# A change to a kernel

A Trainium2 kernel in raw Bass. Each change is traced through the code before it is run; then its result is given, and at the end why.

## The inputs

From the reference program:

~~~python
kernel_name = 'mk_recurrent_d2_jaxref_r8_56ee85'
~~~

The reference program's inputs, by name, type and shape:

~~~text
L0_attn_x: float32 [4, 1024, 128]
L0_attn_Wq: float32 [128, 128]
L0_attn_Wk: float32 [128, 128]
L0_attn_Wv: float32 [128, 128]
L0_attn_Wproj: float32 [128, 128]
L0_attn_lq1: float32 [8]
L0_attn_lk1: float32 [8]
L0_attn_lq2: float32 [8]
L0_attn_lk2: float32 [8]
L0_ffn_w_gate: float32 [352, 128]
L0_ffn_w_up: float32 [352, 128]
L0_ffn_w_down: float32 [128, 352]
L1_attn_Wq: float32 [128, 128]
L1_attn_Wk: float32 [128, 128]
L1_attn_Wv: float32 [128, 128]
L1_attn_Wo: float32 [128, 128]
L1_attn_norm_const: float32 [1, 16, 1, 1]
L1_ffn_wg: float32 [8, 128]
L1_ffn_w1: float32 [8, 256, 128]
L1_ffn_w3: float32 [8, 256, 128]
L1_ffn_w2: float32 [8, 128, 256]
~~~

## The kernel

This version passes the check below. Parts that the changes do not touch are left out, as marked.

~~~python
import math
from contextlib import ExitStack, contextmanager
import numpy as np
import concourse.bass as bass
from concourse import mybir
F32 = mybir.dt.float32
F16 = mybir.dt.float16
U32 = mybir.dt.uint32
ALU = mybir.AluOpType
ACT = mybir.ActivationFunctionType
AX = mybir.AxisListType
ds = bass.ds
P = 128
BATCH, T, C = 4, 1024, 128
# ... lines 15 to 32 left out
SETS, SET = 2, BATCH // 2
SLOTS = (SET * 2 * T + EXPERTS * (P - 1)) // P
ROW = C + 1
# ... lines 36 to 54 left out
def once(eng, sem, count):
    if not (isinstance(count, int) and count <= 0):
        eng.wait_ge(sem, count)
@contextmanager
def phase(nc, label):
    sems = []
    with ExitStack() as ctx:
        def sb(name, cols, dt=F32):
            return ctx.enter_context(nc.sbuf_tensor(f"{label}_{name}", [P, cols], dt))[:, :]
        def bank(name, banks=1, dt=F32):
            return ctx.enter_context(nc.psum_tensor(f"{label}_{name}", [P, banks * (512 if dt == F32 else 1024)], dt))[:, :]
        def sem(name):
            sems.append(nc.alloc_semaphore(name=f"{label}_{name}"))
# ... lines 68 to 71 left out
def load_x(eng, io, m, b, start=0, end=KB):
    src = io["L0_attn_x"].rearrange("b (t p) c -> b p t c", p=P)[b]
    dst = m.x[:, b * T:(b + 1) * T].rearrange("p (t c) -> p t c", c=C)
    return eng.dma_start(dst[:, start:end], src[:, start:end])
def project_phase(nc, io, m):
    with phase(nc, "project") as (sb, bank, sem), ExitStack() as ctx:
# ... lines 78 to 103 left out
        for gu in range(2):
            jobs.append([(fp4_ratio[0:r, (3 * gu + i) * P:(3 * gu + i + 1) * P], r, P) for i, (_, r) in enumerate(ICH)])
# ... lines 106 to 119 left out
        qk_psum = qkv4[:, :, 0:2 * C].rearrange("p t (h d) -> p t h d", d=HD)
        part = [[x.rearrange("p (h s d) -> p h s d", s=4, d=HD) for x in pair] for pair in parts]
# ... lines 122 to 127 left out
        def run(eng, body, after=lambda u: None):
# ... lines 129 to 141 left out
        def _(dve):
            def body(a, b, c, d):
# ... lines 144 to 150 left out
                if a:
                    g, odd = a
                    once(dve, normed, g)
# ... lines 154 to 166 left out
                if c:
                    g, odd = c
                    dve.wait_ge(turned, g + 1)
                    once(dve, k_low, g)
# ... lines 171 to 177 left out
                if a:
# ... lines 179 to 182 left out
                    once(dve, xn_saved[odd], (g - odd) * 8)
                    once(dve, x_turned, g - 1)
# ... lines 185 to 215 left out
            def keep_weights(j):
# ... lines 217 to 219 left out
                else:
                    for i, (_, r) in enumerate(ICH):
                        ins = nc.vector.tensor_copy(m.down_w[0:r, i * P:(i + 1) * P], ps_w[0:r, i * P:(i + 1) * P])
                ins.then_inc(w_kept, 1)
            def after(u):
                if u == -2:
                    centre_values()
                    dve.wait_ge(ident_made, 1)
                    nc.vector.tensor_copy(m.ident16, m.ident).then_inc(ident_made, 1)
# ... lines 229 to 243 left out
        def _(sp):
# ... lines 245 to 264 left out
        def _(pool):
# ... lines 266 to 274 left out
            nc.gpsimd.memset(m.ident, 0.0).then_inc(const_made, 1)
            nc.gpsimd.memset(m.block_mask, 1.0).then_inc(const_made, 1)
            pool.wait_ge(const_made, 2)
            nc.gpsimd.affine_select(out=m.ident, in_=m.ident, compare_op=ALU.not_equal, fill=1.0, base=0,
# ... lines 279 to 287 left out
        def _(act):
# ... lines 289 to 294 left out
            def body(a, b, c, d):
# ... lines 296 to 300 left out
                if b:
                    g, odd = b
                    for h in range(2):
                        act.wait_ge(qkv_made[h], g + 1)
                        tiles = slice(h * GT // 2, (h + 1) * GT // 2)
                        nc.scalar.activation(sq.rearrange("p (t c) -> p t c", t=GT)[:, tiles], qkv4[:, tiles, 0:2 * C],
                                             ACT.Square).then_inc(squared, 1)
                        dst = m.v[:, ds((g - odd) * (T // 2), T)].rearrange("p (w t d) -> p t w d", w=PAIRS, d=C // PAIRS)
                        nc.scalar.activation(dst[:, odd * GT + h * GT // 2:odd * GT + (h + 1) * GT // 2],
                                             qkv4[:, tiles, 2 * C:3 * C].rearrange("p t (w d) -> p t w d", d=C // PAIRS),
# ... lines 311 to 338 left out
        def _(pe):
            def turn_quads(group, quads):
                g, odd = group
                for q in quads:
                    if q >= 2:
                        pe.wait_ge(qk_kept[q - 2], g + 1)
                    else:
                        once(pe, qk_kept[q + 2], g)
# ... lines 347 to 351 left out
            def body(a, b, c, d):
                if b:
# ... lines 354 to 357 left out
                    for h in range(2):
                        once(pe, half_normed[h], g)
                        once(pe, v_kept[h], g)
                        for j in range(h * GT // 2, (h + 1) * GT // 2):
                            ins = nc.tensor.matmul(qkv4[:, j, 0:3 * C], xn_t[odd][:, j * P:(j + 1) * P],
                                                   m.att_w[:, 0:3 * C], start=True, stop=True)
# ... lines 364 to 371 left out
                if a:
                    g, odd = a
                    pe.wait_ge(normed, g + 1)
                    once(pe, xt_kept, g)
                    for j in range(GT):
                        ins = nc.tensor.transpose(ps_xt[:, j * P:(j + 1) * P], xn[odd][:, j * P:(j + 1) * P], m.ident)
# ... lines 378 to 380 left out
            def after(u):
# ... lines 382 to 385 left out
                once(pe, w_kept, j)
                at = 0
                for src, rows, cols in jobs[j]:
                    ins = nc.tensor.transpose(ps_w[0:cols, at:at + rows], src, m.ident[0:rows, 0:rows])
# ... lines 390 to 431 left out
def attention_phase(nc, io, m):
    with phase(nc, "attend") as (sb, bank, sem), ExitStack() as ctx:
# ... lines 434 to 463 left out
        s_made, exp_made = ([[sem(f"{n}{k}_{p}") for p in range(2)] for k in range(NU)] for n in ("s_made", "exp_made"))
# ... lines 465 to 505 left out
        def _(sp):
# ... lines 507 to 520 left out
        def _(pool):
# ... lines 522 to 529 left out
            def mask(it, k):
                slot, u = divmod(k, NU)
                for pair in range(2):
                    pool.wait_ge(exp_made[u][pair], 2 * it + slot + 1)
                    pool.sem_inc(mask_go, 1)
                    for _, _, at, _ in UNITS[u][1]:
# ... lines 536 to 539 left out
            def square_heads(it):
                once(pool, head_var_made, it)
# ... lines 542 to 544 left out
            def quad(it, slot, last=False, heads_of=None):
                for u, (qc, segs) in enumerate(UNITS):
                    k = slot * NU + u
                    if u == 3 and not last:
                        once(pool, pv_made[NU - 1], 2 * it + slot)
# ... lines 550 to 573 left out
        def _(act):
            def exp(it, k, pair):
# ... lines 576 to 579 left out
                else:
                    once(act, pv_made[NU + u - PROBS // 2], 2 * it + slot)
# ... lines 582 to 602 left out
        def _(dve):
# ... lines 604 to 619 left out
            def place(it, n):
# ... lines 621 to 626 left out
                if n == 1:
                    dve.wait_ge(x_turned, it + 1)
                    once(dve, up_made, 4 * it)
# ... lines 630 to 679 left out
        def _(pe):
            def wait_free(it, *use):
# ... lines 682 to 688 left out
                elif user[0] == "gate":
                    once(pe, h_made, 4 * it + user[1] + 1)
                else:
                    once(pe, exp_made[user[1] % NU][user[2]], 2 * it + user[1] // NU + 1)
            def turn_x(it):
# ... lines 694 to 699 left out
                for i in range(GT):
                    ins = nc.tensor.transpose(dst[:, i * P:(i + 1) * P], xq[:, i * P:(i + 1) * P], m.ident)
# ... lines 702 to 715 left out
            def values(it, k):
# ... lines 717 to 720 left out
                if segs[0][0] == 0:
                    if qc >= 1:
                        pe.wait_ge(o_kept[qc - 1], 2 * it + slot + 1)
                    else:
                        once(pe, o_kept[NQC - 1], 2 * it + slot)
# ... lines 726 to 743 left out
            def turn_hidden(it, i):
                pe.wait_ge(hq_made, 4 * it + i + 1)
                once(pe, g_made, 4 * it + i)
                for c, (s, r) in enumerate(ICH):
                    ins = nc.tensor.transpose(ps_f[0:r, c * P:(c + 1) * P], hq[:, s:s + r], m.ident)
# ... lines 749 to 782 left out
def scatter_rows(pool, m, rows, scattered):
    for t, c in rows:
        g, j = divmod(t, SET * T // P)
        pool.indirect_dma_start(m.slots, bass.IndirectOffsetOnAxis(m.slot_index[g][c][:, j:j + 1], 0),
                                m.rows[c][:, t * ROW:(t + 1) * ROW], None).then_inc(scattered, 16)
def linear_phase(nc, io, m):
    with phase(nc, "linear") as (sb, bank, sem), ExitStack() as ctx:
        TB = T // P
        HT = 2
        PARTS = TB // HT
# ... lines 793 to 801 left out
        qk_sq = sb("qk_square", HT * 2 * C)
        qk = sb("qk1", TB * 2 * C)
# ... lines 804 to 806 left out
        LG, SG, TS = TB * EXPERTS, SET * TB * EXPERTS, SET * TB
# ... lines 808 to 811 left out
        before, earlier = sb("tokens_before", P), sb("experts_before", EXPERTS * EXPERTS)
# ... lines 813 to 819 left out
        after = sb("next_expert", BODIES, U32)
        slot1, slot2 = sb("slot1", TS), sb("slot2", TS)
        ps_f, ps_b, ps_c = bank("ps_f", 2), bank("ps_b", 2), bank("ps_c", 4)
# ... lines 823 to 835 left out
        qkv_made, qk_squared, v_kept, nsum_made, nroot_made, nrec_made, qk_normed = (
            [sem(f"{n}{i}") for i in range(PARTS)] for n in (
                "qkv_made", "qk_squared", "v_kept", "nsum_made", "nroot_made", "nrec_made", "qk_normed"))
        kv_made, kv_masked, kvo_made, kvo_kept = (sem(n) for n in ("kv_made", "kv_masked", "kvo_made", "kvo_kept"))
        q_turned, qt_kept, s_made, s_kept = (sem(n) for n in ("q_turned", "qt_kept", "s_made", "s_kept"))
# ... lines 841 to 844 left out
        c4 = ps_c.rearrange("p (t c) -> p t c", c=512)
        qk_tile = qk.rearrange("p (t c) -> p t c", c=2 * C)
        batch = lambda x, u: x[:, u * T:(u + 1) * T]
        of_set = lambda x, u: x[:, u % SET * LG:(u % SET + 1) * LG]
        row = lambda c, t: m.rows[c][:, t * ROW:(t + 1) * ROW]
        token = lambda t: m.rows[0][:, t * ROW:t * ROW + C]
# ... lines 851 to 853 left out
        def bank_pair(part):
            return c4[:, (part % 2) * HT:(part % 2 + 1) * HT]
# ... lines 856 to 863 left out
        def _(sp):
# ... lines 865 to 868 left out
            for u in range(BATCH):
                for h in range(2):
                    sp.wait_ge(normed[h], u + 1)
                once(sp, row_copied, 16 * u)
                sp.dma_start(rows[1][:, u * TB:(u + 1) * TB, 0:C],
                             rows[0][:, u * TB:(u + 1) * TB, 0:C]).then_inc(row_copied, 16)
# ... lines 875 to 881 left out
        def _(dve):
# ... lines 883 to 886 left out
            def turn_heads(u):
                dve.wait_ge(head_normed, u + 1)
                once(dve, proj_made, u)
# ... lines 890 to 904 left out
            def norm_terms(u):
                dve.wait_ge(sdev_made, u + 1)
                once(dve, normed[1], u)
# ... lines 908 to 935 left out
            def norm_qk(u, part):
# ... lines 937 to 939 left out
                if part == 0:
                    once(dve, q_turned, u)
                dve.wait_ge(v_kept[part], u + 1)
                dst = qk_tile[:, part * HT:(part + 1) * HT].rearrange("p t (h d) -> p t h d", d=HD)
                nc.vector.scalar_tensor_tensor(out=dst, in0=bcast(nrec.rearrange("p (t h) -> p t h", t=HT), 3, HD), scalar=1e12,
                                               in1=bank_pair(part)[:, :, 0:2 * C].rearrange("p t (h d) -> p t h d", d=HD),
                                               op0=ALU.min, op1=ALU.mult).then_inc(qk_normed[part], 1)
            def mask_kv(u):
                dve.wait_ge(kv_made, u + 1)
                nc.vector.tensor_tensor(kv, ps_b[:, 0:P], m.block_mask, ALU.mult).then_inc(kv_masked, 1)
            def place_pairs(g):
                dve.wait_ge(rank_made, g + 1)
                then(nc.vector.tensor_scalar(n_tiles, ps_b[:, 512 + SG:512 + SG + EXPERTS], P / 2 - 0.5, 1.0 / P, ALU.add, ALU.mult), g, 12)
# ... lines 953 to 957 left out
                then(nc.vector.scalar_tensor_tensor(out=grid(place), in0=bcast(first, 1, TS), scalar=float(P),
                                                    in1=grid(ps_b[:, 512:512 + SG]), op0=ALU.mult, op1=ALU.add), g, 16)
# ... lines 960 to 1005 left out
            def turn(u, heads=True, tokens=True, result=True):
# ... lines 1007 to 1027 left out
                if u % SET == SET - 1:
                    place_pairs(u // SET)
# ... lines 1030 to 1034 left out
        def _(pool):
# ... lines 1036 to 1038 left out
            def scatter(n, end):
                pool.wait_ge(row_copied, 16 * SET)
# ... lines 1041 to 1043 left out
            for c in range(2):
                nc.gpsimd.iota(m.rows[c].bitcast(U32).rearrange("p (t c) -> p t c", c=ROW)[:, :, C], pattern=[[2 * P, TILES]],
# ... lines 1046 to 1060 left out
            def turn(u, heads=True, tokens=True, result=True):
                if tokens:
                    add_x(u + 1)
                if heads:
                    normalise_heads(u + 2)
                if u == SET - 1:
                    scatter(0, NOW)
                if u == SET:
                    scatter(NOW, 2 * TS)
            normalise_heads(1)
            add_x(0)
            pool.wait_ge(row_marked, 2)
            run(pool, turn)
            pool.wait_ge(row_copied, 16 * BATCH)
            pool.wait_ge(index_made, SETS)
            pool.sem_inc(scatter_go, 1)
            scatter_rows(pool, m, [(t, c) for t in range(TS, TS + SOON) for c in range(2)], soon_scattered)
            pool.wait_ge(scattered, 16 * 2 * TS)
            pool.wait_ge(soon_scattered, 16 * 2 * SOON)
        @block.scalar
        def _(act):
            def dev(u):
                act.wait_ge(mom_made, u + 1)
                nc.scalar.activation(sdev, moments.rearrange("p (t k) -> p t k", k=2)[:, :, 1], ACT.Sqrt,
                                     bias=m.eps_ln[:, 0:1]).then_inc(sdev_made, 1)
            def norm(u):
                act.wait_ge(shift_made, u + 1)
                for h in range(2):
                    for j in half(h):
                        ins = nc.scalar.activation(token(u * TB + j), m.x[:, u * T + j * P:u * T + (j + 1) * P], ACT.Identity,
                                                   bias=shift[:, j:j + 1], scale=rstd[:, j:j + 1])
                    ins.then_inc(normed[h], 1)
            def keep_x(u, h):
                cols = slice(h * T // 2, (h + 1) * T // 2)
                act.wait_ge(x_turned[h], u + 1)
                nc.scalar.activation(xt[:, cols], ps_f[:, cols], ACT.Copy).then_inc(xt_kept[h], 1)
            def square_qk(u, part):
                act.wait_ge(qkv_made[part], u + 1)
                if part >= 1:
                    act.wait_ge(nsum_made[part - 1], u + 1)
                else:
                    once(act, nsum_made[PARTS - 1], u)
                nc.scalar.activation(qk_sq.rearrange("p (t c) -> p t c", t=HT), bank_pair(part)[:, :, 0:2 * C],
                                     ACT.Square).then_inc(qk_squared[part], 1)
                nc.scalar.activation(v[:, part * HT * P:(part + 1) * HT * P].rearrange("p (t c) -> p t c", t=HT),
                                     bank_pair(part)[:, :, 2 * C:3 * C], ACT.Copy).then_inc(v_kept[part], 1)
            def root_qk(u, part):
                act.wait_ge(nsum_made[part], u + 1)
                nc.scalar.activation(nroot, nsum, ACT.Sqrt).then_inc(nroot_made[part], 1)
            def keep_kvo(u):
                act.wait_ge(kvo_made, u + 1)
                nc.scalar.activation(kvo, ps_b[:, P:2 * P], ACT.Copy).then_inc(kvo_kept, 1)
            def keep_q(u):
                act.wait_ge(q_turned, u + 1)
                nc.scalar.activation(q_t, ps_b, ACT.Copy).then_inc(qt_kept, 1)
            def keep_s(u):
                act.wait_ge(s_made, u + 1)
                nc.scalar.activation(batch(m.s1, u), ps_b, ACT.Copy).then_inc(s_kept, 1)
            nc.scalar.activation(hdev, m.head_var, ACT.Sqrt, bias=m.eps_head[:, 0:1],
                                 scale=1.0 / (2 * HD * (1.0 - LAMBDA_INIT) ** 2)).then_inc(hdev_made, 1)
            dev(0), norm(0), keep_x(0, 0), keep_x(0, 1), square_qk(0, 0), root_qk(0, 0)
            def turn(u, heads=True, tokens=True, result=True):
                square_qk(u, 1)
                root_qk(u, 1)
                if result:
                    keep_s(u - 1)
                square_qk(u, 2)
                root_qk(u, 2)
                if tokens:
                    dev(u + 1)
                square_qk(u, 3)
                if tokens:
                    norm(u + 1)
                    keep_x(u + 1, 0)
                root_qk(u, 3)
                if tokens:
                    keep_x(u + 1, 1)
                    square_qk(u + 1, 0)
                keep_kvo(u)
                if tokens:
                    root_qk(u + 1, 0)
                keep_q(u)
            run(act, turn)
# ... lines 1144 to 1149 stand in the diff
                for j in range(TB):
                    ins = nc.tensor.matmul(ps_f[:, j * P:(j + 1) * P], y_t[:, j * P:(j + 1) * P], m.att_w[:, 3 * P:4 * P],
                                           start=True, stop=True)
# ... lines 1153 to 1158 stand in the diff
                    ins.then_inc(x_turned[h], 1)
            def route_logits(u):
# ... lines 1161 to 1166 stand in the diff
                                               start=True, stop=True)
# ... lines 1168 to 1173 stand in the diff
                for j in range(HT):
                    tile = part * HT + j
                    ins = nc.tensor.matmul(bank_pair(part)[:, j, 0:3 * C], xt[:, tile * P:(tile + 1) * P], m.att_w[:, 4 * P:7 * P],
                                           start=True, stop=True)
                ins.then_inc(qkv_made[part], 1)
            def count_ranks(g):
                pe.wait_ge(hot_made, SET * (g + 1))
                pe.wait_ge(s_kept, SET * (g + 1) - 1)
                rank = ps_b[:, 512:512 + SG + EXPERTS]
                nc.tensor.matmul(rank, before16, hot, start=True, stop=False)
                for j in range(1, TS + 1):
                    ins = nc.tensor.matmul(rank[:, j * EXPERTS:SG + EXPERTS], ones16, hot[:, 0:SG + EXPERTS - j * EXPERTS],
# ... lines 1186 to 1191 stand in the diff
                    once(pe, s_kept, u)
                for j in range(part * HT, (part + 1) * HT):
                    ins = nc.tensor.matmul(ps_b[:, 0:P], v[:, j * P:(j + 1) * P], qk_tile[:, j, C:2 * C],
                                           start=j == 0, stop=j == TB - 1)
# ... lines 1196 to 1201 stand in the diff
                for j in range(TB):
# ... lines 1203 to 1208 stand in the diff
                pe.wait_ge(qt_kept, u + 1)
# ... lines 1210 to 1217 stand in the diff
                if tokens:
                    project(u + 1)
                project_qkv(u, 1)
                if result:
                    attend(u - 1)
                project_qkv(u, 2)
                if u % SET == SET - 1:
                    count_ranks(u // SET)
                project_qkv(u, 3)
                for part in range(PARTS - 1):
                    multiply_kv(u, part)
                if tokens:
                    turn_x(u + 1)
                    route_logits(u + 1)
                multiply_kv(u, PARTS - 1)
                if tokens:
                    project_qkv(u + 1, 0)
                multiply_kvo(u)
                turn_q(u)
            run(pe, turn)
            attend(BATCH - 1)
def expert_phase(nc, io, out, m):
    with phase(nc, "expert") as (sb, bank, sem), ExitStack() as ctx:
        SB = BODY
        TT = 4
        HANDS = SET * T // P // TT
        READY = -(-SLOTS // SB) + 1
        EARLY = 5
        gap_exp, w_1, w_2 = sb("gap_exp", TILES), sb("weight1", TILES), sb("weight2", TILES)
        x_in = m.x_pairs
        x_t = [sb(f"x_t{i}", P) for i in range(3)]
        th, silu = [sb(f"tanh{i}", EI) for i in range(3)], [sb(f"silu{i}", EI) for i in range(3)]
        act_e, act_t = [sb(f"hidden{i}", EI) for i in range(3)], [sb(f"hidden_t{i}", EI) for i in range(2)]
        y_out = [sb(f"y_out{i}", TRIO * P) for i in range(2)]
        goal, spare = sb("goal", SETS * SLOTS, U32), sb("spare_row", BODY, U32)
        goal_now = [sb(f"goal_now{i}", TRIO, U32) for i in range(2)]
        y_in = [sb(f"y_in{k}", 2 * TT * P) for k in range(HANDS)]
        y_sum, ty, res = ([sb(f"{n}{k}", TT * P) for k in range(HANDS)] for n in ("y_sum", "y_tanh", "result"))
        ps_h = [bank(f"ps_h{i}") for i in range(3)]
        ps_x, ps_a = ([bank(f"{n}{i}") for i in range(2)] for n in ("ps_x", "ps_a"))
        ps_y = bank("ps_y")
        weigh, rows_scattered, spare_made = sem("weigh"), sem("rows_scattered"), sem("spare_made")
        x_loaded = [sem(f"x_loaded{i}") for i in range(2)]
        x_turned, xt_kept, h_made, th_made, silu_made, a_made, a_turned, at_kept, y_made, y_kept = (
            [sem(f"{n}{i}") for i in range(SB)] for n in (
                "x_turned", "xt_kept", "h_made", "th_made", "silu_made", "a_made", "a_turned", "at_kept", "y_made", "y_kept"))
        goal_kept, goal_set, y_sent = ([sem(f"{n}{i}") for i in range(2)] for n in ("goal_kept", "goal_set", "y_sent"))
        y_loaded, weighed1, weighed2, summed, ty_made, gated, scaled, res_made, stored = (
            [sem(f"{n}{k}") for k in range(HANDS)] for n in (
                "y_loaded", "weighed1_", "weighed2_", "summed", "ty_made", "gated", "scaled", "res_made", "stored"))
        send_go = sem("send_go")
        y_v = m.outputs[SPARE:SPARE + 2 * BATCH * T].rearrange("(n p) c -> p n c", p=P)
        out_v = out.rearrange("b (t p) c -> p (b t) c", p=P)
        by_tile = lambda x: x.rearrange("p (t c) -> p t c", c=C)
        x_tile = lambda s: x_in[s // TRIO][:, s % TRIO * ROW:s % TRIO * ROW + C]
        choice = lambda k, w: y_in[k].rearrange("p (t w c) -> p t w c", w=2, c=C)[:, :, w]
        FIRST_SENT = (-(-SLOTS // TRIO) + 1) // 2, -(-SLOTS // TRIO) // 2
        def first_tile(k, n):
            return TT * n if k == 0 else TT * (HANDS + k)
        def tiles_of(x, k, n):
            return x[:, ds(first_tile(k, n), TT)]
        def run(eng, pairs, rest):
            pairs(0, first=True)
            with eng.Fori(1, READY) as b:
                pairs(b)
            with eng.Fori(READY, READY + HANDS) as b:
                pairs(b, tok=b - READY)
            for b in range(READY + HANDS, BODIES):
                pairs(b, last=b == BODIES - 1)
            rest(BODIES - 1)
        last_hands = [(k, HANDS if k == 0 else 0) for k in range(HANDS)]
        block = ctx.enter_context(nc.Block())
        @block.sync
        def _(sp):
            def load_next(b, wait_rows=False):
                for i in range(2):
                    sp.wait_ge(x_turned[TRIO * i + TRIO - 1], b + 1)
                    sp.wait_ge(goal_kept[i], b + 1)
                    if wait_rows and i == SLOTS // TRIO % 2:
                        sp.wait_ge(rows_scattered, 16 * 2 * (SET * T // P - SOON))
                    load_tiles(sp, m, b + 1, i).then_inc(x_loaded[i], 16)
            def load_y(k, n):
                once(sp, summed[k], n)
                sp.dma_start(by_tile(y_in[k]), y_v[:, ds(2 * first_tile(k, n), 2 * TT)]).then_inc(y_loaded[k], 16)
            def store(k, n):
                sp.wait_ge(res_made[k], n + 1)
                sp.dma_start(out_v[:, ds(first_tile(k, n), TT)], by_tile(res[k])).then_inc(stored[k], 16)
            SECOND = SLOTS // SB
            load_next(0)
            with sp.Fori(1, SECOND - 1) as b:
                load_next(b)
            load_next(SECOND - 1, wait_rows=True)
            for b in range(SECOND, READY):
                load_next(b)
            for i in range(2):
                sp.wait_ge(y_sent[i], 16 * TRIO * FIRST_SENT[i])
            load_y(0, 0)
# ... lines 1315 to 1337 left out
        def _(pool):
            def send(b, i):
                pool.wait_ge(goal_kept[i], b + 1)
                once(pool, y_sent[i], 16 * TRIO * b)
# ... lines 1342 to 1349 left out
            def weigh_first(k, n):
                pool.wait_ge(weigh, 4)
                pool.wait_ge(y_loaded[k], 16 * n + 16)
                nc.gpsimd.tensor_tensor(choice(k, 0), choice(k, 0), bcast(tiles_of(w_1, k, n), 2, C), ALU.mult).then_inc(weighed1[k], 1)
# ... lines 1354 to 1357 left out
            later = [(t, c) for t in range(SET * T // P + SOON, TILES) for c in range(2)]
# ... lines 1359 to 1379 left out
        def _(dve):
# ... lines 1381 to 1387 left out
            def keep_goal(b, i):
                once(dve, x_loaded[i], 16 * b)
                nc.vector.tensor_tensor(goal[:, ds(BODY * b + TRIO * i, TRIO)],
                                        x_in[i].bitcast(U32).rearrange("p (j c) -> p j c", c=ROW)[:, :, C],
                                        spare[:, TRIO * i:TRIO * (i + 1)], ALU.max).then_inc(goal_kept[i], 1)
            def keep_y(b, s):
                dve.wait_ge(y_made[s], b + 1)
                if s % TRIO == 0:
                    once(dve, y_sent[s // TRIO], 16 * TRIO * b)
                nc.vector.tensor_copy(y_out[s // TRIO][:, s % TRIO * P:(s % TRIO + 1) * P], ps_y[:, 0:P]).then_inc(y_kept[s], 1)
            def weigh_second(k, n):
                dve.wait_ge(y_loaded[k], 16 * n + 16)
                nc.vector.tensor_tensor(choice(k, 1), choice(k, 1), bcast(tiles_of(w_2, k, n), 2, C), ALU.mult).then_inc(weighed2[k], 1)
# ... lines 1401 to 1404 left out
            def finish(k, n):
# ... lines 1406 to 1409 left out
                once(dve, stored[k], 16 * n)
# ... lines 1411 to 1446 left out
        def _(act):
# ... lines 1448 to 1489 left out
        def _(pe):
            def turn_x(b, s):
                if s % TRIO == 0:
                    once(pe, x_loaded[s // TRIO], 16 * b)
                if s >= 2:
                    pe.wait_ge(xt_kept[s - 2], b + 1)
                else:
                    once(pe, xt_kept[SB + s - 2], b)
                nc.tensor.transpose(ps_x[s % 2][:, 0:P], x_tile(s), m.ident).then_inc(x_turned[s], 1)
            def up(b, s, expert):
# ... lines 1500 to 1502 left out
                else:
                    once(pe, a_made[SB + s - 3], b)
                nc.tensor.matmul(ps_h[s % 3], x_t[s % 3], m.w13[:, ds(expert * (2 * EI), 2 * EI)], start=True,
                                 stop=True).then_inc(h_made[s], 1)
            def turn_a(b, s):
# ... lines 1508 to 1510 left out
                else:
                    once(pe, at_kept[SB + s - 2], b)
                for c in range(2):
                    ins = nc.tensor.transpose(ps_a[s % 2][:, c * P:(c + 1) * P], act_e[s % 3][:, c * P:(c + 1) * P], m.ident)
                ins.then_inc(a_turned[s], 1)
            def down(b, s, expert):
# ... lines 1517 to 1519 left out
                else:
                    once(pe, y_kept[SB - 1], b)
# ... lines 1522 to 1561 left out
def build(nc, io, out):
    with ExitStack() as ctx:
# ... lines 1564 to 1567 left out
        m.outputs = nc.dram_tensor("expert_outputs", (SPARE + 2 * BATCH * T, C), F32, kind="Internal").ap()
# ... lines 1569 to 1571 left out
        m.ident, m.block_mask = sb("ident", P), sb("block_mask", P)
# ... lines 1573 to 1586 left out
        m.slot_index = [[sb(f"slot_index{g}_{c}", SET * T // P, U32) for c in range(2)] for g in range(SETS)]
# ... lines 1588 to 1600 left out
def laid_out(given):
    subs = [given[n].reshape(PAIRS, QUADS, 2, HD, C).transpose(0, 2, 1, 3, 4).reshape(C, C).T
            for n in ("L0_attn_Wq", "L0_attn_Wk")]
    proj = given["L0_attn_Wproj"].T.reshape(PAIRS, QUADS, 2 * HD, C).transpose(1, 0, 2, 3).reshape(C, C)
    att = [*subs, given["L0_attn_Wv"].T, proj, *(given[n].T for n in ("L1_attn_Wq", "L1_attn_Wk", "L1_attn_Wv", "L1_attn_Wo"))]
    up = np.concatenate([given["L1_ffn_w1"], given["L1_ffn_w3"]], axis=1)
    down = given["L1_ffn_w2"].reshape(EXPERTS, C, EI // P, P)
    return {"att_w_laid": np.concatenate(att, axis=1), "w13_laid": up.transpose(2, 0, 1).reshape(C, EXPERTS * 2 * EI),
            "w2_laid": down.transpose(3, 0, 2, 1).reshape(P, EXPERTS * EI), "wg_laid": given["L1_ffn_wg"].T}
def kernel(**inputs):
# ... lines 1611 to 1623 left out
    out = nc.dram_tensor("out", (BATCH, T, C), F32, kind="ExternalOutput").ap()
    build(nc, io, out)
    return run_bass_kernel_spmd(nc, [arrays], core_ids=[0]).results[0]["out"]
~~~

## The check

Each version is built for the chip and then run in the instruction-level simulator with its race detector on. The run must end, and the outputs must be finite and agree with the reference within bounds. A version can fail by a data race, a semaphore race, a deadlock, NaN or inf, wrong values, a read of memory that it has not written, or a refusal by the build. The simulator fills memory that was never written with NaN and refuses most reads of bytes that still belong to an earlier tile. The race detector takes semaphore waits and drains, with what follows from them, as order. Queue order serves between TensorE's matmuls and transposes, except in the row-tile case below; on another engine it does not order a compute instruction's write after an earlier compute instruction's read, whatever the distance. It also counts as data races, when nothing orders them, two engines on one PSUM bank and 32-partition quadrant, reads included; two matmuls from different row tiles of one tiling mode into one bank and quadrant; and two Pool instructions in which different Q7 cores both read or both write the same 16 partitions, the cores being counted from each operand's start partition. A wait on an engine's compute instruction covers its earlier compute instructions. Most reads of SBUF or PSUM bytes last written under another tensor's name are refused, padding included.

## Change 1, to the kernel above

~~~diff
--- before.py
+++ after.py
@@ -1144,6 +1144,9 @@
             keep_s(BATCH - 1)
         @block.tensor
         def _(pe):
+            def stay_awake(n):
+                for _ in range(n):
+                    nc.tensor.matmul(c4[:, 0, 3 * C:4 * C], m.ident, m.ident, start=True, stop=True)
             def project(u):
                 pe.wait_ge(y_turned, u + 1)
                 once(pe, route[0], u)
@@ -1153,6 +1156,7 @@
                 ins.then_inc(proj_made, 1)
             def turn_x(u):
                 for h in range(2):
+                    stay_awake(5 if h == 0 else 1)
                     pe.wait_ge(normed[h], u + 1)
                     for j in half(h):
                         ins = nc.tensor.transpose(ps_f[:, j * P:(j + 1) * P], token(u * TB + j), m.ident)
@@ -1161,6 +1165,7 @@
                 if u == 0:
                     pe.wait_ge(wg_loaded, 16)
                 for h in range(2):
+                    stay_awake(1)
                     pe.wait_ge(xt_kept[h], u + 1)
                     for j in half(h):
                         ins = nc.tensor.matmul(ps_f[:, j * EXPERTS:(j + 1) * EXPERTS], xt[:, j * P:(j + 1) * P], m.wg,
@@ -1168,6 +1173,7 @@
                 ins.then_inc(logits_made, 1)
             def project_qkv(u, part):
                 if part >= 2:
+                    stay_awake(3)
                     pe.wait_ge(qk_normed[part - 2], u + 1)
                 else:
                     once(pe, qk_normed[PARTS + part - 2], u)
@@ -1186,6 +1192,8 @@
                                            start=False, stop=j == TS)
                 ins.then_inc(rank_made, 1)
             def multiply_kv(u, part):
+                if part >= 2:
+                    stay_awake(4)
                 pe.wait_ge(qk_normed[part], u + 1)
                 pe.wait_ge(v_kept[part], u + 1)
                 if part == 0:
@@ -1196,6 +1204,7 @@
                 if part == PARTS - 1:
                     ins.then_inc(kv_made, 1)
             def turn_q(u):
+                stay_awake(2)
                 pe.wait_ge(kvo_kept, u + 1)
                 if u % SET == SET - 1:
                     pe.wait_ge(route[16], u // SET + 1)
@@ -1203,6 +1212,7 @@
                     ins = nc.tensor.transpose(ps_b[:, j * P:(j + 1) * P], qk_tile[:, j, 0:C], m.ident)
                 ins.then_inc(q_turned, 1)
             def multiply_kvo(u):
+                stay_awake(2)
                 pe.wait_ge(kv_masked, u + 1)
                 nc.tensor.matmul(ps_b[:, P:2 * P], kv, m.att_w[:, 7 * P:8 * P], start=True, stop=True).then_inc(kvo_made, 1)
             def attend(u):
@@ -1210,8 +1220,10 @@
                 for j in range(TB):
                     ins = nc.tensor.matmul(ps_b[:, j * P:(j + 1) * P], q_t[:, j * P:(j + 1) * P], kvo, start=True, stop=True)
                 ins.then_inc(s_made, 1)
+            stay_awake(10)
             pe.wait_ge(const_made, 6)
             project(0)
+            stay_awake(15)
             turn_x(0)
             route_logits(0), project_qkv(0, 0)
             def turn(u, heads=True, tokens=True, result=True):
~~~

### Trace

1. Hunks in order.
- New helper `stay_awake(n)`: n matmuls of `m.ident` by `m.ident` into `c4[:, 0, 3 * C:4 * C]`, start and stop set, no semaphore.
- `turn_x`: 5 or 1 of them before `wait_ge(normed[h], u + 1)`.
- `route_logits`: 1 before `wait_ge(xt_kept[h], u + 1)`.
- `project_qkv`, part >= 2: 3 before `wait_ge(qk_normed[part - 2], u + 1)`.
- `multiply_kv`, part >= 2: 4 before its waits.
- `turn_q` and `multiply_kvo`: 2 each before their waits.
- Preamble: 10 before `wait_ge(const_made, 6)`, 15 after `project(0)`.

2. Which bank is the target? `ps_c` is `bank("ps_c", 4)`, 2048 fp32 columns, and `c4` cuts it with c=512, so t is the bank. `c4[:, 0, 384:512]` is bytes 1536 to 2047 of the first bank of `ps_c`, on all 128 partitions and therefore all four quadrants. `bank_pair(part)` is `c4[:, (part % 2) * HT:(part % 2 + 1) * HT]` with HT = 2. Parts 0 and 2 use banks 0 and 1; parts 1 and 3 use banks 2 and 3. The real matmuls write columns 0:384, so the bytes are disjoint but bank 0 is shared.

3. Are the operands legal? Both inputs are the SBUF tile `m.ident`, 128 by 128, and the output is 128 fp32 columns inside one bank. `m.ident` is written by `memset` and `affine_select` in `project_phase`, under the same name. The lines that end a phase are left out; `stay_awake(10)` ahead of `const_made` depends on them. No space is added.

4. Does `start=True` break an accumulation? The Trainium skill, PSUM — Partial Sum Buffer, states that `first_mm` clears the written-bits of the whole bank but not the data. The only printed matmuls into bank 0 are those of `project_qkv`, each with `start=True, stop=True`. The open groups in `multiply_kv` and `count_ranks` sit in `ps_b`. Values stay intact.

5. Who else touches bank 0? ScalarE in `square_qk` reads `bank_pair(part)[:, :, 0:2 * C]` and `[:, :, 2 * C:3 * C]` after `act.wait_ge(qkv_made[part], u + 1)`. VectorE in `norm_qk` reads `bank_pair(part)[:, :, 0:2 * C]` as `in1` and then increments `qk_normed[part]`. The same PSUM page states that two engines on one bank and quadrant collide even on disjoint columns, and the check counts that as a data race. Each `stay_awake` therefore needs an order against the part 0 and part 2 readers.

6. Preamble. `stay_awake(10)`, `stay_awake(15)`, and those in `turn_x(0)` and `route_logits(0)` all precede `project_qkv(0, 0)` on TensorE. The readers wait for `qkv_made[0] >= 1`, and a wait on that matmul covers earlier TensorE instructions. These are ordered before the reads.

7. Trip u = 0 on TensorE: `project(1)`, `project_qkv(0, 1)`, possibly `attend(-1)` (the flags passed by `run` are left out), then `project_qkv(0, 2)`.
- `project_qkv(0, 1)` runs `once(pe, qk_normed[3], 0)`, which `once` skips because the count is 0.
- `project(1)` waits `y_turned >= 2` and `route[0] >= 1`.
- `project_qkv(0, 2)` then issues `stay_awake(3)` into bank 0, and only afterwards `wait_ge(qk_normed[0], 1)`.

Is anything earlier on TensorE a wait that covers `norm_qk(0, 0)`? The wait that frees bank 0 is `qk_normed[0] >= 1`, and the new matmuls stand ahead of it. `y_turned` and `route[0]` would cover it only if VectorE runs `norm_qk(0, 0)` before those increments. That VectorE order is left out. On the printed lines the three matmuls are unordered against `square_qk(0, 0)` and `norm_qk(0, 0)`.

8. A place independent of that order: `project_qkv(u, 3)`. Just before it, `project_qkv(u, 2)` writes bank 0 and increments `qkv_made[2]` to u + 1, which releases `square_qk(u, 2)` on ScalarE. For u = 0, `0 % SET` is 0, not 1, so `count_ranks` is skipped. The next TensorE instructions are `stay_awake(3)` into bank 0, with no wait between them and the increment. ScalarE's `Square` read of bank 0 follows `qkv_made[2] >= 1`, which covers only TensorE work up to that matmul. The three later writes and the read share bank and quadrants, and neither waits on the other. This is a race on every schedule.

9. Other trips. u = 2 repeats step 8 exactly. For u = 1 and u = 3, `count_ranks` intervenes with waits on `hot_made` and on `s_kept >= 1` or `>= 3`. `keep_s(u - 1)` is issued before `square_qk(u, 2)`, so the `s_kept` wait does not cover that read; the lines behind `hot_made` are left out.

10. Remaining places.
- `multiply_kv(u, 2)`: `stay_awake(4)` follows only waits on parts 0 and 1, so it is open against `norm_qk(u, 2)`.
- `multiply_kv(u, 3)`, `turn_x(u + 1)` and `route_logits(u + 1)`: these come after `qk_normed[2]` and `v_kept[2]` reached u + 1, so they are covered.
- `multiply_kvo` and `turn_q`: these follow `project_qkv(u + 1, 0)`; `multiply_kvo`'s pair has no wait before it and races `square_qk(u + 1, 0)`.
- No wait or increment is added, removed or recounted, so semaphores and progress are unchanged.

11. Weighing. The build, the counts and the values hold. The first fault should be a PSUM bank conflict on the first bank of `ps_c` in trip 0. It is possible at `project_qkv(0, 2)` and certain at `project_qkv(0, 3)`, where `stay_awake(3)` meets ScalarE's read in `square_qk(0, 2)`. The detector is expected to report a data race.

Verdict before the run: it fails with a data race (chance of passing: 3 in 100).

### Result

The version failed with a data race.

~~~text
PsumBankConflict: PSUM bank conflict (core 0): PE WRITE(linear_ps_c) and the earlier Activation READ(linear_ps_c) both use PSUM bank 4, partitions 0-31, and nothing orders them: the earlier instruction is Activation instruction #507 and engine PE is only synchronized with Activation instructions through #505.
Prior Instruction I-4143 : ACT Activation out=[dt.float32@linear_v1_set:[[1024, 128], [1, 256]]] in=[dt.float32@linear_ps_c_set+256:[[2048, 128], [512, 2], [1, 128]], 0, 1, 0] func=ActivationFunctionType.Copy  update:S[linear_v_kept0]++1
Current Instruction I-4385 :  PE Matmult out=[dt.float32@linear_ps_c_set+384:[[2048, 128], [1, 128]]] in=[dt.float32@ident_set:[[128, 128], [1, 128]], dt.float32@ident_set:[[128, 128], [1, 128]]] start_tensor_calc=True stop_tensor_calc=True tile_size=(128, 128) tile_position=(0, 0) 
~~~

## Trying a fix

Step 7 found this: PE is synchronized through Activation #505, so `stay_awake(3)` of `project_qkv(0, 2)`, ahead of `qk_normed[0]`, meets the `v_kept0` read (#507) in PSUM bank 4. Steps 8 and 10 name the same slip in `project_qkv(u, 3)`, `multiply_kv(u, 2)`, `multiply_kvo` and `turn_q`.

~~~diff
--- before.py
+++ after.py
@@ -1145,7 +1145,7 @@
         @block.tensor
         def _(pe):
-            def stay_awake(n):
+            def stay_awake(n, t=0):
                 for _ in range(n):
-                    nc.tensor.matmul(c4[:, 0, 3 * C:4 * C], m.ident, m.ident, start=True, stop=True)
+                    nc.tensor.matmul(c4[:, t, 3 * C:4 * C], m.ident, m.ident, start=True, stop=True)
             def project(u):
                 pe.wait_ge(y_turned, u + 1)
@@ -1174,6 +1174,6 @@
             def project_qkv(u, part):
                 if part >= 2:
-                    stay_awake(3)
                     pe.wait_ge(qk_normed[part - 2], u + 1)
+                    stay_awake(3, part % 2 * HT)
                 else:
                     once(pe, qk_normed[PARTS + part - 2], u)
@@ -1193,8 +1193,10 @@
                 ins.then_inc(rank_made, 1)
             def multiply_kv(u, part):
-                if part >= 2:
+                if part == PARTS - 1:
                     stay_awake(4)
                 pe.wait_ge(qk_normed[part], u + 1)
                 pe.wait_ge(v_kept[part], u + 1)
+                if part == 2:
+                    stay_awake(4)
                 if part == 0:
                     once(pe, s_kept, u)
@@ -1205,5 +1207,5 @@
                     ins.then_inc(kv_made, 1)
             def turn_q(u):
-                stay_awake(2)
+                stay_awake(2, HT)
                 pe.wait_ge(kvo_kept, u + 1)
                 if u % SET == SET - 1:
@@ -1213,5 +1215,5 @@
                 ins.then_inc(q_turned, 1)
             def multiply_kvo(u):
-                stay_awake(2)
+                stay_awake(2, HT)
                 pe.wait_ge(kv_masked, u + 1)
                 nc.tensor.matmul(ps_b[:, P:2 * P], kv, m.att_w[:, 7 * P:8 * P], start=True, stop=True).then_inc(kvo_made, 1)
~~~

Each extra matmul now follows the `qk_normed` wait that frees its bank, and `norm_qk` itself waits for `v_kept`, so both readers are covered. Before `multiply_kvo` and `turn_q`, `multiply_kv(u, 3)` has freed the second pair until `project_qkv(u + 1, 1)`. Counts and space stay as they were, and no open group shares these banks. The left-out lines, such as the order around `const_made`, are the remaining risk. Chance of passing: 93 in 100.

The patched version passed the check.

The run confirms that no race is left, though no hunk was tested alone and the patched version was not run on a chip. The patch cures the fault. It gives up filling the waits of `project_qkv` parts 2 and 3 and `multiply_kv` part 2. "Each extra matmul now follows the `qk_normed` wait" is false of the preamble's: they precede `project_qkv(0, 0)`. On the printed lines, `ps_b`'s second bank would serve in trips 0 and 2 before `multiply_kv(u, 2)`'s waits; left-out lines could still use that bank.

## Why change 1 failed

The rule comes from the Trainium skill, PSUM — Partial Sum Buffer: two engines on one bank and quadrant collide whatever the columns. Before the change, `pe.wait_ge(qk_normed[part - 2], u + 1)` stood ahead of every write to the shared banks in parts 2 and 3, and it covers the ScalarE copy too, because `norm_qk` waits on `v_kept[part]`. The change put `stay_awake(3)` ahead of that wait, so its write to bank 0 was not ordered after the copy. By the same page a chip would be harmed where the accesses overlap in time: status 1004 and wrong reads (not run).

The trace in hindsight. The verdict before the run was right. Steps 2 and 5 found the shared bank, and step 7 the pair. Step 7 rested on left-out VectorE lines; the message settles that doubt, since TensorE was not yet ordered after the `v_kept[0]` copy. Step 11 rated that site "possible" and `project_qkv(0, 3)` "certain"; the report names part 0, which is reached first. The further races of steps 8 and 10 were not reported, as the first one ended the run, and they were not run separately; the patched version mends those places as well. Step 3 rested on left-out phase-ending lines, and the pass shows that the calls ahead of `const_made` are accepted.

To carry over. When filler matmuls are added into unused PSUM columns, work out the bank they fall in and list every ScalarE and VectorE access to it. At each call site, check whether the wait that frees the bank comes before or after the filler. A filler whose bank has no earlier access that is still unordered needs no such wait, provided that the later ScalarE and VectorE accesses to the bank, writes included, wait (directly or through another engine's wait) for the increment of a TensorE matmul or transpose at or after it, as in the preamble.
